# A change to a kernel

A Trainium2 kernel in Tile. Each change is traced through the code before it is run; then its result is given, and at the end why.

## The kernel

This version passes the check below.

~~~python
import math
from contextlib import ExitStack
import concourse.bass as bass
import concourse.tile as tile
from concourse import mybir
from concourse.masks import make_identity
from concourse._compat import with_exitstack
F16 = mybir.dt.float16
F32 = mybir.dt.float32
AF = mybir.ActivationFunctionType
ALU = mybir.AluOpType
AX = mybir.AxisListType
PSUM = bass.MemoryType.PSUM
DRAM = bass.MemoryType.DRAM
P = 128
XS = 16.0
WS = 256.0
KS = 64.0
QS = 16.0
PS = 4096.0
VS = 64.0
@with_exitstack
def tile_decoder(ctx: ExitStack, tc: tile.TileContext, x, cx, Wq1, bq1, Wk1, bk1, Wv1, bv1,
                 Wq, Wk, Wv, Wo, qnw, knw, rw, rb, eb, out):
    nc = tc.nc
    B, S, E = x.shape
    L = cx.shape[1]
    D1, H1 = Wq1.shape[1:]
    G1 = Wk1.shape[2]
    J1 = H1 // G1
    NC = E // P
    KVH = Wk.shape[1] // P
    G = Wq.shape[1] // Wk.shape[1]
    NQ = S // P
    NF = L // P
    REM = L - NF * P
    NT = NF + NQ + 1
    NPAIR = (NT + 1) // 2
    TL = NF // 2
    NEX = rw.shape[0]
    assert NF % 2 == 0 and NQ == 2 and 0 < REM < P and NC == 4 and G == 4 and NT == 15
    M1 = D1 * G1
    const = ctx.enter_context(tc.tile_pool(name="const", bufs=1))
    p1 = ctx.enter_context(tc.tile_pool(name="p1", bufs=1))
    p2 = ctx.enter_context(tc.tile_pool(name="p2", bufs=2))
    pst = ctx.enter_context(tc.tile_pool(name="pst", bufs=3))
    pkv = ctx.enter_context(tc.tile_pool(name="pkv", bufs=4))
    pS = ctx.enter_context(tc.tile_pool(name="pS", bufs=8))
    pP = ctx.enter_context(tc.tile_pool(name="pP", bufs=5))
    dr = ctx.enter_context(tc.tile_pool(name="dr", bufs=1, space=DRAM))
    q_ps = ctx.enter_context(tc.tile_pool(name="q_ps", bufs=2, space=PSUM))
    v_ps = ctx.enter_context(tc.tile_pool(name="v_ps", bufs=2, space=PSUM))
    k_ps = ctx.enter_context(tc.tile_pool(name="k_ps", bufs=1, space=PSUM))
    m_ps = ctx.enter_context(tc.tile_pool(name="m_ps", bufs=1, space=PSUM))
    t_ps = ctx.enter_context(tc.tile_pool(name="t_ps", bufs=2, space=PSUM))
    def tps(name):
        return t_ps.tile([P, 512], F32, tag="t", name=name)
    def split(dst_h, dst_l, src, scale):
        nc.scalar.activation(dst_h, src, AF.Copy, scale=scale)
        nc.vector.scalar_tensor_tensor(dst_l, src, scale, dst_h, ALU.mult, ALU.subtract)
    ident = const.tile([P, P], F32, name="ident")
    make_identity(nc, ident)
    lnps = const.tile([P, 1], F32, name="lnps")
    nc.gpsimd.memset(lnps, math.log(PS))
    mhalf = const.tile([P, 8], F32, name="mhalf")
    nc.gpsimd.memset(mhalf, -0.5)
    kw = const.tile([P, 2], F32, name="kw")
    nc.sync.dma_start(out=kw[:, 0:1], in_=qnw.rearrange("(p o) -> p o", o=1))
    nc.sync.dma_start(out=kw[:, 1:2], in_=knw.rearrange("(p o) -> p o", o=1))
    kwc = const.tile([P, 1], F32, name="kwc")
    nc.vector.scalar_tensor_tensor(kwc, kw[:, 0:1], KS / math.sqrt(P), kw[:, 1:2], ALU.mult, ALU.mult)
    y = [[const.tile([P, E], F32, name=f"y_{b}_{i}") for i in range(NQ)] for b in range(B)]
    W1 = const.tile([P, 2, NC, 3 * M1], F16, name="W1")
    b1 = const.tile([P, 3 * M1], F32, name="b1")
    def prep1():
        bqt = p2.tile([P, D1 * H1], F32, tag="xt", name="bqt")
        nc.sync.dma_start(out=bqt, in_=bq1.rearrange("(o d) h -> o (d h)", o=1).broadcast_to([P, D1 * H1]))
        nc.vector.tensor_reduce(b1[:, 0:M1], bqt.rearrange("p (m j) -> p m j", j=J1), AX.X, ALU.add)
        nc.sync.dma_start(out=b1[:, M1:2 * M1], in_=bk1.rearrange("(o d) h -> o (d h)", o=1).broadcast_to([P, M1]))
        nc.sync.dma_start(out=b1[:, 2 * M1:], in_=bv1.rearrange("(o d) h -> o (d h)", o=1).broadcast_to([P, M1]))
        for c in range(NC):
            wq = pst.tile([P, D1 * H1], F32, tag="st", name=f"w1q_{c}")
            nc.sync.dma_start(out=wq, in_=Wq1[c * P:(c + 1) * P].rearrange("c d h -> c (d h)"))
            wf = p2.tile([P, 3 * M1], F32, tag="w1f", name=f"w1f_{c}", bufs=1)
            nc.sync.dma_start(out=wf[:, M1:2 * M1], in_=Wk1[c * P:(c + 1) * P].rearrange("c d h -> c (d h)"))
            nc.sync.dma_start(out=wf[:, 2 * M1:], in_=Wv1[c * P:(c + 1) * P].rearrange("c d h -> c (d h)"))
            nc.vector.tensor_reduce(wf[:, 0:M1], wq.rearrange("p (m j) -> p m j", j=J1), AX.X, ALU.add)
            split(W1[:, 0, c, :], W1[:, 1, c, :], wf, WS)
    def layernorm(dst, src, name):
        st = p2.tile([P, 6], F32, tag="bnst", name=f"bnst_{name}")
        nc.vector.bn_stats(st, src)
        mv = p2.tile([P, 2], F32, tag="bnmv", name=f"bnmv_{name}")
        nc.vector.bn_aggr(mv, st)
        nc.vector.tensor_scalar(mv[:, 1:2], mv[:, 1:2], 1e-5, None, ALU.add)
        rs = p2.tile([P, 1], F32, tag="bnrs", name=f"bnrs_{name}")
        nc.gpsimd.tensor_tensor(rs, mv[:, 1:2], mhalf[:, 0:1], ALU.pow)
        nc.vector.tensor_scalar(dst, src, mv[:, 0:1], rs, ALU.subtract, ALU.mult)
    def stage1(b, i):
        n = f"{b}_{i}"
        xt = p2.tile([P, E], F32, tag="xt", name=f"xt_{n}")
        nc.sync.dma_start(out=xt, in_=x[b, i * P:(i + 1) * P, :])
        yield
        tp = tps(f"x1tp_{n}")
        for c in range(NC):
            nc.tensor.transpose(tp[:, c * P:(c + 1) * P], xt[:, c * P:(c + 1) * P], ident)
        xT = p1.tile([P, 2, NC * P], F16, tag="xT", name=f"xT_{n}")
        split(xT[:, 0, :], xT[:, 1, :], tp, XS)
        ps = k_ps.tile([P, 512], F32, tag="k", name=f"p1_{n}")
        mm3(ps[:, :3 * M1], [(xT[:, 0, c * P:(c + 1) * P], xT[:, 1, c * P:(c + 1) * P],
                              W1[:, 0, c, :], W1[:, 1, c, :]) for c in range(NC)])
        qkv = p1.tile([P, 3, M1], F32, tag="qkv", name=f"qkv_{n}")
        nc.vector.scalar_tensor_tensor(qkv.rearrange("p a m -> p (a m)"), ps[:, :3 * M1], 1.0 / (XS * WS), b1,
                                       ALU.mult, ALU.add)
        yield
        qv = qkv[:, 0, :].rearrange("p (d g) -> p d g", g=G1)
        kv = qkv[:, 1, :].rearrange("p (d g) -> p d g", g=G1)
        vv = qkv[:, 2, :].rearrange("p (e g) -> p g e", g=G1)
        DH = D1 // 2
        sc = p1.tile([P, D1, D1], F32, tag="sc", name=f"sc_{n}")
        mx = p1.tile([P, 3, D1], F32, tag="mx1", name=f"mx_{n}")
        ot = p1.tile([P, D1, G1], F32, tag="ot", name=f"ot_{n}")
        for k in range(2):
            dd = slice(k * DH, (k + 1) * DH)
            pr = pS.tile([P, DH, D1, G1], F32, tag="S", name=f"pr_{n}_{k}")
            sh = [P, DH, D1, G1]
            nc.vector.tensor_tensor(pr, qv[:, dd].unsqueeze(2).broadcast_to(sh), kv.unsqueeze(1).broadcast_to(sh), ALU.mult)
            nc.vector.tensor_reduce(sc[:, dd], pr, AX.X, ALU.add)
            yield
        nc.vector.tensor_reduce(mx[:, 0, :], sc, AX.X, ALU.max)
        nc.vector.tensor_tensor(sc, sc, mx[:, 0, :].unsqueeze(2).broadcast_to([P, D1, D1]), ALU.subtract)
        nc.scalar.activation(sc, sc, AF.Exp, scale=1.0 / math.sqrt(D1))
        nc.vector.tensor_reduce(mx[:, 1, :], sc, AX.X, ALU.add)
        nc.vector.reciprocal(mx[:, 2, :], mx[:, 1, :])
        for k in range(2):
            dd = slice(k * DH, (k + 1) * DH)
            pr = pS.tile([P, DH, G1, D1], F32, tag="S", name=f"pr2_{n}_{k}")
            sh = [P, DH, G1, D1]
            nc.gpsimd.tensor_tensor(pr, sc[:, dd].unsqueeze(2).broadcast_to(sh), vv.unsqueeze(1).broadcast_to(sh), ALU.mult)
            nc.vector.tensor_reduce(ot[:, dd], pr, AX.X, ALU.add)
            yield
        nc.vector.tensor_tensor(ot, ot, mx[:, 2, :].unsqueeze(2).broadcast_to([P, D1, G1]), ALU.mult)
        nc.vector.tensor_tensor(xt.rearrange("p (m j) -> p m j", j=J1), xt.rearrange("p (m j) -> p m j", j=J1),
                                ot.rearrange("p d g -> p (d g)").unsqueeze(2).broadcast_to([P, M1, J1]), ALU.add)
        layernorm(y[b][i], xt, f"1_{n}")
        yield
    def mm3(dst, quads, start=True, stop=True, skip=False):
        n = len(quads)
        for k, (ah, al, bh, bl) in enumerate(quads):
            nc.tensor.matmul(dst, ah, bh, start=start and k == 0, stop=False, skip_group_check=skip)
            nc.tensor.matmul(dst, ah, bl, start=False, stop=False, skip_group_check=skip)
            nc.tensor.matmul(dst, al, bh, start=False, stop=stop and k == n - 1, skip_group_check=skip)
    Wt = {}
    def wprep_kv(h):
        w = p2.tile([P, 2, NC, 2 * P], F16, tag="wkv", name=f"wkv_{h}")
        Wt["kv", h] = w
        s = pst.tile([P, NC, 2 * P], F32, tag="st", name=f"st_kv_{h}")
        nc.sync.dma_start(out=s[:, :, 0:P], in_=Wk[:, h * P:(h + 1) * P].rearrange("(c p) d -> p c d", p=P))
        nc.sync.dma_start(out=s[:, :, P:], in_=Wv[:, h * P:(h + 1) * P].rearrange("(c p) d -> p c d", p=P))
        split(w[:, 0], w[:, 1], s, WS)
    def wprep_q(h):
        w = p1.tile([P, 2, NC, G * P], F16, tag="wq", name=f"wq_{h}")
        Wt["q", h] = w
        for a in range(0, NC, 2):
            s = pst.tile([P, 2, G * P], F32, tag="st", name=f"st_q_{h}_{a}")
            nc.sync.dma_start(out=s, in_=Wq[a * P:(a + 2) * P, h * G * P:(h + 1) * G * P].rearrange("(c p) d -> p c d", p=P))
            split(w[:, 0, a:a + 2], w[:, 1, a:a + 2], s, WS)
    def wprep_o(h):
        w = p1.tile([P, 2, G, E], F16, tag="wo", name=f"wo_{h}")
        Wt["o", h] = w
        for a in range(0, G, 2):
            s = pst.tile([P, 2, E], F32, tag="st", name=f"st_o_{h}_{a}")
            r0 = (h * G + a) * P
            nc.sync.dma_start(out=s, in_=Wo[r0:r0 + 2 * P, :].rearrange("(c p) d -> p c d", p=P))
            split(w[:, 0, a:a + 2], w[:, 1, a:a + 2], s, WS)
    kvd = [[dr.tile([P, 2 * 2 * NC * P], F16, name=f"kvd_{b}_{p}") for p in range(NPAIR)] for b in range(B)]
    kvt = {}
    RW = 2 * NC * REM
    def nk(t):
        return REM if t == NT - 1 else P
    def kview(tile_, t):
        if t == NT - 1:
            return tile_[:, :RW].rearrange("p (l c k) -> p l c k", l=2, c=NC)
        o = (t % 2) * 2 * NC * P
        return tile_[:, o:o + 2 * NC * P].rearrange("p (l c k) -> p l c k", l=2, c=NC)
    def tiles_of(p):
        return [t for t in (2 * p, 2 * p + 1) if t < NT]
    src = {}
    def kv_load(u, p):
        h, b = divmod(u, B)
        kt = pkv.tile([P, 2 * 2 * NC * P], F16, tag="kv", name=f"kv_{u}_{p}")
        kvt[u, p] = kt
        w = RW if p == NPAIR - 1 else 2 * 2 * NC * P
        if h > 0:
            nc.sync.dma_start(out=kt[:, :w], in_=kvd[b][p][:, :w])
            return
        if p == TL:
            return
        s = pst.tile([P, 2, E], F32, tag="st", name=f"cst_{b}_{p}")
        src[b, p] = s
        if p == NPAIR - 1:
            nc.sync.dma_start(out=s[:REM, 0, :], in_=cx[b, NF * P:, :])
        else:
            nc.sync.dma_start(out=s, in_=cx[b, 2 * p * P:(2 * p + 2) * P, :].rearrange("(t p) e -> p t e", p=P))
    def kv_make(u, p):
        h, b = divmod(u, B)
        if h > 0:
            return
        kt = kvt[u, p]
        for t in tiles_of(p):
            k = nk(t)
            tp = tps(f"kvtp_{b}_{t}")
            for c in range(NC):
                sc = y[b][t - NF][:, c * P:(c + 1) * P] if p == TL else src[b, p][:k, t % 2, c * P:(c + 1) * P]
                nc.tensor.transpose(tp[:, c * k:(c + 1) * k], sc, ident[:k, :k])
            v = kview(kt, t)
            split(v[:, 0], v[:, 1], tp[:, :NC * k].rearrange("p (c k) -> p c k", c=NC), XS)
        w = RW if p == NPAIR - 1 else 2 * 2 * NC * P
        if KVH > 1:
            nc.sync.dma_start(out=kvd[b][p][:, :w], in_=kt[:, :w])
    KT, VT, QT = {}, {}, {}
    PW = XS * WS
    def proj_new(u):
        KT[u] = p2.tile([P, 2, NT * P], F16, tag="KT", name=f"KT_{u}")
        VT[u] = (p2.tile([P, NT, P + 1], F16, tag="Vh", name=f"Vh_{u}"),
                 p2.tile([P, NT, P], F16, tag="Vl", name=f"Vl_{u}"))
        QT[u] = p2.tile([P, 2, G, S], F16, tag="QT", name=f"QT_{u}")
        nc.gpsimd.memset(KT[u][:, :, (NT - 1) * P + REM:], 0.0)
        nc.gpsimd.memset(VT[u][0][:, :, P:], 1.0)
    def kv_proj(u, p):
        h, b = divmod(u, B)
        wkv = Wt["kv", h]
        ts_ = tiles_of(p)
        n = len(ts_)
        k = nk(ts_[0])
        ps = k_ps.tile([P, 2, 2 * P], F32, tag="k", name=f"kvp_{u}_{p}")
        for j, t in enumerate(ts_):
            v = kview(kvt[u, p], t)
            mm3(ps[:k, j, :], [(v[:, 0, c], v[:, 1, c], wkv[:, 0, c], wkv[:, 1, c]) for c in range(NC)])
        ss = p2.tile([P, 2], F32, tag="kss", name=f"kss_{u}_{p}")
        kn = p2.tile([P, 2, P], F32, tag="kn", name=f"kn_{u}_{p}")
        for j in range(n):
            nc.scalar.activation(kn[:k, j, :], ps[:k, j, 0:P], AF.Square, accum_out=ss[:k, j:j + 1])
        rk = p2.tile([P, 2], F32, tag="krk", name=f"krk_{u}_{p}")
        nc.gpsimd.tensor_scalar(ss[:k, :n], ss[:k, :n], 1.0 / P, 1e-6 * PW * PW, ALU.mult, ALU.add)
        nc.gpsimd.tensor_tensor(rk[:k, :n], ss[:k, :n], mhalf[:k, :n], ALU.pow)
        vh, vl = VT[u]
        t0 = ts_[0]
        nc.scalar.activation(vh[:k, t0:t0 + n, 0:P], ps[:k, :n, P:], AF.Copy, scale=VS / PW)
        nc.vector.scalar_tensor_tensor(vl[:k, t0:t0 + n, :], ps[:k, :n, P:], VS / PW, vh[:k, t0:t0 + n, 0:P],
                                       ALU.mult, ALU.subtract)
        nc.vector.tensor_tensor(kn[:k, :n, :], ps[:k, :n, 0:P], rk[:k, :n].unsqueeze(2).broadcast_to([k, n, P]), ALU.mult)
        tp = tps(f"ktp_{u}_{p}")
        for j in range(n):
            nc.tensor.transpose(tp[:, j * k:(j + 1) * k], kn[:k, j, :], ident[:k, :k])
        d = KT[u][:, :, t0 * P:t0 * P + n * k]
        nc.scalar.activation(d[:, 0], tp[:, :n * k], AF.Copy, scale=kwc)
        nc.vector.scalar_tensor_tensor(d[:, 1], tp[:, :n * k], kwc, d[:, 0], ALU.mult, ALU.subtract)
    def q_proj(u, i):
        h, b = divmod(u, B)
        wq = Wt["q", h]
        ps = k_ps.tile([P, G, P], F32, tag="k", name=f"qp_{u}_{i}")
        v = kview(kvt[u, TL], NF + i)
        mm3(ps.rearrange("p g d -> p (g d)"), [(v[:, 0, c], v[:, 1, c], wq[:, 0, c], wq[:, 1, c]) for c in range(NC)])
        ss = p2.tile([P, G], F32, tag="qss", name=f"qss_{u}_{i}")
        qn = p2.tile([P, G, P], F32, tag="qn", name=f"qn_{u}_{i}")
        for g in range(G):
            nc.scalar.activation(qn[:, g, :], ps[:, g, :], AF.Square, accum_out=ss[:, g:g + 1])
        rq = p2.tile([P, G], F32, tag="qrq", name=f"qrq_{u}_{i}")
        nc.gpsimd.tensor_scalar(ss, ss, 1.0 / (P * QS * QS), 1e-6 * PW * PW / (QS * QS), ALU.mult, ALU.add)
        nc.gpsimd.tensor_tensor(rq, ss, mhalf[:, :G], ALU.pow)
        nc.vector.tensor_tensor(qn, ps, rq.unsqueeze(2).broadcast_to([P, G, P]), ALU.mult)
        tp = tps(f"qtp_{u}_{i}")
        for g in range(G):
            nc.tensor.transpose(tp[:, g * P:(g + 1) * P], qn[:, g, :], ident)
        d = QT[u][:, :, :, i * P:(i + 1) * P]
        tv = tp.rearrange("p (g d) -> p g d", g=G)
        nc.scalar.copy(d[:, 0], tv)
        nc.vector.tensor_tensor(d[:, 1], tv, d[:, 0], ALU.subtract)
    CH = 4
    NCH = (NT + CH - 1) // CH
    Sc, Pc, Mx, Mb, Acc, OT = {}, {}, {}, {}, {}, {}
    ES = 1.0 / (KS * QS)
    def qk(n, p):
        u, g = divmod(n, G)
        ts_ = tiles_of(p)
        m = len(ts_)
        ps = q_ps.tile([P, 2, S], F32, tag="q", name=f"s_{n}_{p}")
        kt, qt = KT[u], QT[u]
        for j, t in enumerate(ts_):
            a = kt[:, :, t * P:(t + 1) * P]
            mm3(ps[:, j, :], [(a[:, 0], a[:, 1], qt[:, 0, g], qt[:, 1, g])])
        c, o = divmod(2 * p, CH)
        if o == 0:
            Sc[n, c] = pS.tile([P, CH, S], F32, tag="S", name=f"S_{n}_{c}")
        sv = Sc[n, c][:, o:o + m, :]
        nc.scalar.copy(sv, ps[:, :m, :])
        if p == 0:
            Mx[n] = p2.tile([P, 2, S], F32, tag="M", name=f"M_{n}")
        elif p == 1:
            nc.vector.tensor_tensor(Mx[n], ps, Sc[n, 0][:, 0:2, :], ALU.max)
        elif m == 2:
            nc.vector.tensor_tensor(Mx[n], ps, Mx[n], ALU.max)
        else:
            k = nk(NT - 1)
            nc.vector.tensor_tensor(Mx[n][:k, 0, :], ps[:k, 0, :], Mx[n][:k, 0, :], ALU.max)
    def qmax(n):
        M = Mx.pop(n)
        nc.vector.tensor_tensor(M[:, 0, :], M[:, 0, :], M[:, 1, :], ALU.max)
        mp = m_ps.tile([P, 2, S], F32, tag="m", name=f"mp_{n}")
        for i in range(NQ):
            nc.tensor.transpose(mp[:, 0, i * P:(i + 1) * P], M[:, 0, i * P:(i + 1) * P], ident)
        m = p2.tile([P, NQ], F32, tag="mq", name=f"mq_{n}")
        nc.vector.tensor_reduce(m, mp[:, 0, :].rearrange("p (i k) -> p i k", i=NQ), AX.X, ALU.max)
        for i in range(NQ):
            nc.tensor.transpose(mp[:, 1, i * P:(i + 1) * P], m[:, i:i + 1].broadcast_to([P, P]), ident)
        Mb[n] = mp
    def soft(n, c):
        s = Sc.pop((n, c))
        m = min(CH, NT - c * CH)
        sv = s[:, :m, :]
        nc.vector.tensor_tensor(sv, sv, Mb[n][:, 1, :].unsqueeze(1).broadcast_to([P, m, S]), ALU.subtract)
        pt = pP.tile([P, 2, CH, S], F16, tag="P", name=f"P_{n}_{c}")
        Pc[n, c] = pt
        nc.scalar.activation(pt[:, 0, :m, :], sv, AF.Exp, bias=lnps, scale=ES)
        nc.scalar.activation(sv, sv, AF.Exp, bias=lnps, scale=ES)
        nc.gpsimd.tensor_tensor(pt[:, 1, :m, :], sv, pt[:, 0, :m, :], ALU.subtract)
    def pv(n, t):
        u, g = divmod(n, G)
        vh, vl = VT[u]
        c, o = divmod(t, CH)
        pt = Pc[n, c]
        if t == 0:
            Acc[n] = v_ps.tile([P, 2, 2 * P], F32, tag="v", name=f"o_{n}")
        k = nk(t)
        for i in range(NQ):
            a = Acc[n][:, i, :]
            ph = pt[:k, 0, o, i * P:(i + 1) * P]
            pl = pt[:k, 1, o, i * P:(i + 1) * P]
            nc.tensor.matmul(a[:, :P + 1], ph, vh[:k, t, :], start=t == 0 and i == 0, stop=False, skip_group_check=True)
            nc.tensor.matmul(a[:, :P], ph, vl[:k, t, :], start=False, stop=False, skip_group_check=True)
            nc.tensor.matmul(a[:, :P + 1], pl, vh[:k, t, :], start=False, stop=t == NT - 1 and i == NQ - 1,
                             skip_group_check=True)
    def oevac(n):
        u, g = divmod(n, G)
        a = Acc.pop(n)
        rl = p2.tile([P, NQ], F32, tag="rl", name=f"rl_{n}")
        nc.vector.reciprocal(rl, a[:, :, P])
        o = p2.tile([P, NQ, P], F32, tag="o", name=f"on_{n}")
        nc.vector.tensor_tensor(o, a[:, :, :P], rl.unsqueeze(2).broadcast_to([P, NQ, P]), ALU.mult)
        tp = tps(f"otp_{n}")
        for i in range(NQ):
            nc.tensor.transpose(tp[:, i * P:(i + 1) * P], o[:, i, :], ident)
        if g == 0:
            OT[u] = p2.tile([P, 2, G, S], F16, tag="OT", name=f"OT_{u}")
        d = OT[u]
        nc.scalar.copy(d[:, 0, g, :], tp[:, :S])
        nc.vector.tensor_tensor(d[:, 1, g, :], tp[:, :S], d[:, 0, g, :], ALU.subtract)
    def wout(u, i):
        h, b = divmod(u, B)
        wo = Wt["o", h]
        d = OT[u]
        ps = tps(f"wo_{u}_{i}")
        mm3(ps, [(d[:, 0, g, i * P:(i + 1) * P], d[:, 1, g, i * P:(i + 1) * P], wo[:, 0, g], wo[:, 1, g]) for g in range(G)])
        nc.vector.scalar_tensor_tensor(y[b][i], ps, 1.0 / (VS * WS), y[b][i], ALU.mult, ALU.add)
    rwT = const.tile([P, NC, NEX], F32, name="rwT")
    rbb = const.tile([P, NEX], F32, name="rbb")
    ebt = const.tile([NEX, E], F32, name="ebt")
    def prep3():
        nc.sync.dma_start(out=rbb, in_=rb.rearrange("(o e) -> o e", o=1).broadcast_to([P, NEX]))
        nc.sync.dma_start(out=ebt, in_=eb)
        r = p2.tile([NEX, E], F32, tag="xt", name="rw_in")
        nc.sync.dma_start(out=r, in_=rw)
        tp = tps("rwtp")
        for c in range(NC):
            nc.tensor.transpose(tp[:, c * NEX:(c + 1) * NEX], r[:, c * P:(c + 1) * P], ident[:NEX, :NEX])
        nc.vector.tensor_copy(rwT.rearrange("p c e -> p (c e)"), tp[:, :NC * NEX])
    def stage3(b, i):
        n = f"{b}_{i}"
        x2 = p2.tile([P, E], F32, tag="xt", name=f"x2_{n}")
        layernorm(x2, y[b][i], f"2_{n}")
        tp = tps(f"x2tp_{n}")
        for c in range(NC):
            nc.tensor.transpose(tp[:, c * P:(c + 1) * P], x2[:, c * P:(c + 1) * P], ident)
        xT = p1.tile([P, NC, P], F32, tag="xT", name=f"x2T_{n}")
        nc.scalar.copy(xT.rearrange("p c k -> p (c k)"), tp)
        yield
        lp = tps(f"lg_{n}")
        for c in range(NC):
            nc.tensor.matmul(lp[:, :NEX], xT[:, c, :], rwT[:, c, :], start=c == 0, stop=c == NC - 1)
        w = p1.tile([P, 2, NEX], F32, tag="ew", name=f"ew_{n}")
        v = p1.tile([P, 16], F32, tag="ev", name=f"ev_{n}")
        nc.vector.tensor_tensor(w[:, 0], lp[:, :NEX], rbb, ALU.add)
        nc.vector.tensor_reduce(v[:, 8:9], w[:, 0], AX.X, ALU.max, negate=True)
        nc.scalar.activation(w[:, 0], w[:, 0], AF.Exp, bias=v[:, 8:9], accum_out=v[:, 9:10])
        nc.vector.reciprocal(v[:, 10:11], v[:, 9:10])
        nc.vector.tensor_scalar(w[:, 0], w[:, 0], v[:, 10:11], None, ALU.mult)
        nc.vector.max(v[:, 0:8], w[:, 0])
        nc.vector.match_replace(w[:, 1], v[:, 0:8], w[:, 0], 0.0)
        nc.vector.tensor_tensor(w[:, 1], w[:, 0], w[:, 1], ALU.subtract)
        nc.vector.tensor_reduce(v[:, 11:12], v[:, 0:8], AX.X, ALU.add)
        nc.vector.tensor_scalar(v[:, 12:13], v[:, 11:12], 1.0, None, ALU.add)
        yield
        wp = tps(f"wt_{n}")
        nc.tensor.transpose(wp[:NEX, :P], w[:, 1], ident)
        wT = p1.tile([NEX, P], F32, tag="ewT", name=f"ewT_{n}")
        nc.vector.tensor_copy(wT, wp[:NEX, :P])
        bp = tps(f"bm_{n}")
        nc.tensor.matmul(bp, wT, ebt, start=True, stop=True)
        nc.vector.scalar_tensor_tensor(x2, x2, v[:, 12:13], bp, ALU.mult, ALU.add)
        layernorm(x2, x2, f"3_{n}")
        nc.sync.dma_start(out=out[b, i * P:(i + 1) * P, :], in_=x2)
        yield
    work = []
    def at(pos, f, *a):
        work.append((pos, len(work), lambda: f(*a)))
    def spread(lo, hi, gen, parts):
        for k in range(parts):
            work.append((lo + (hi - lo) * k / parts, len(work), lambda: next(gen, None)))
    U = KVH * B
    at(-30, prep1)
    at(-29, wprep_kv, 0)
    at(-28, wprep_q, 0)
    at(2.7, wprep_o, 0)
    at(-6, prep3)
    for b in range(B):
        for i in range(NQ):
            lo = 2 * i + (-10 if b == 0 else 4 * (b - 2))
            spread(lo, lo + 2, stage1(b, i), 7)
    for h in range(1, KVH):
        at(4 * B * h - 7, wprep_kv, h)
        at(4 * B * h - 6, wprep_q, h)
        at(4 * B * h + 2.7, wprep_o, h)
    for u in range(U):
        h, b = divmod(u, B)
        t0 = 4 * (u - 1)
        at(t0 - 0.01, proj_new, u)
        order = [p for p in range(NPAIR) if p != TL]
        steps = [("kv", p) for p in order]
        lat = [("kv", TL), ("q", 0), ("q", 1)]
        steps = steps + lat if u == 0 else lat + steps
        for k, (what, v) in enumerate(steps):
            pos = t0 + 4.0 * k / len(steps)
            if what == "kv":
                at(pos - 0.8, kv_load, u, v)
                at(pos - 0.2 if h == 0 else pos, kv_make, u, v)
                at(pos, kv_proj, u, v)
            else:
                at(pos, q_proj, u, v)
        for g in range(G):
            n = 4 * u + g
            for p in range(NPAIR):
                at(n + p / NPAIR + 0.001, qk, n, p)
            at(n + 1.0, qmax, n)
            for c in range(NCH):
                at(n + 1.05 + 0.25 * c, soft, n, c)
            for t in range(NT):
                at(n + 1.7 + t / NT, pv, n, t)
            at(n + 2.72, oevac, n)
        for i in range(NQ):
            at(4 * u + 6.1 + 0.5 * i, wout, u, i)
            if h == KVH - 1:
                spread(4 * u + 7.2 + i, 4 * u + 8.2 + i, stage3(b, i), 4)
    for _, _, f in sorted(work, key=lambda w: w[:2]):
        f()
_INS = ['x', 'ctx_4096', 'L0_attn_Wq', 'L0_attn_bq', 'L0_attn_Wk', 'L0_attn_bk', 'L0_attn_Wv', 'L0_attn_bv',
        'L0_xattn_Wq', 'L0_xattn_Wk', 'L0_xattn_Wv', 'L0_xattn_Wo', 'L0_xattn_q_norm_w', 'L0_xattn_k_norm_w',
        'L0_ffn_router_weight', 'L0_ffn_router_bias', 'L0_ffn_expert_bias']
def kernel(**inputs):
    import numpy as _np
    import concourse.bacc as _bacc
    import concourse.tile as _tile
    from concourse import mybir as _mybir
    from concourse.bass_utils import run_bass_kernel_spmd as _run
    nc = _bacc.Bacc("TRN2", target_bir_lowering=False, num_devices=1)
    arrays, args = {}, []
    for name in _INS:
        a = _np.ascontiguousarray(inputs[name])
        arrays[f"in_{name}_dram"] = a
        args.append(nc.dram_tensor(f"in_{name}_dram", a.shape, _mybir.dt.from_np(a.dtype), kind="ExternalInput").ap())
    outs = [(inputs["x"].shape, "float32")]
    for i, (shape, dtype) in enumerate(outs):
        dt = _mybir.dt.from_np(_np.dtype(dtype))
        args.append(nc.dram_tensor(f"out_{i}_dram", shape, dt, kind="ExternalOutput").ap())
    with _tile.TileContext(nc) as tc:
        tile_decoder(tc, *args)
    r = _run(nc, [arrays], core_ids=[0])
    return r.results[0]["out_0_dram"]
~~~

## The check

Each version is built for the chip and then run in the instruction-level simulator with its race detector on. The run must end, and the outputs must be finite and agree with the reference within bounds. A version can fail by a data race, a semaphore race, a deadlock, NaN or inf, wrong values, a read of memory that it has not written, or a refusal by the build. The simulator fills memory that was never written with NaN and refuses most reads of bytes that still belong to an earlier tile. Tile gives a tile its slot at its first write; tiles of one tag take their slots in the order in which the code first writes them, while other ready work may be reordered; a deadlock over slots is found when the kernel is built. The race detector takes semaphore waits and drains, with what follows from them, as order. Queue order serves between TensorE's matmuls and transposes, except in the row-tile case below; on another engine it does not order a compute instruction's write after an earlier compute instruction's read, whatever the distance. It also counts as data races, when nothing orders them, two engines on one PSUM bank and 32-partition quadrant, reads included; two matmuls from different row tiles of one tiling mode into one bank and quadrant; and two Pool instructions in which different Q7 cores both read or both write the same 16 partitions, the cores being counted from each operand's start partition. A wait on an engine's compute instruction covers its earlier compute instructions. Most reads of SBUF or PSUM bytes last written under another tensor's name are refused, padding included.

## Change 1, to the kernel above

~~~diff
--- before.py
+++ after.py
@@ -17,6 +17,7 @@
 WS = 256.0
 KS = 64.0
 QS = 16.0
+CFG = dict(TN=0.25, TD=0.5, T1=0.12, T2=0.25, TPV=1.95, TO=0.3, TS=0.02, TSD=0.2, q=2, v=1, k=1, m=1, t=2, S=8, P=5, VR=19, S1=1.5, S3=0.1, WQ0=-15, U0=-37, U1=-15, LP=4, LQ=3, SP=3.8, TW=1.0, tl=True, uni='qkt', u=6)
 PS = 4096.0
 VS = 64.0
 @with_exitstack
@@ -45,19 +46,21 @@
     p2 = ctx.enter_context(tc.tile_pool(name="p2", bufs=2))
     pst = ctx.enter_context(tc.tile_pool(name="pst", bufs=3))
     pkv = ctx.enter_context(tc.tile_pool(name="pkv", bufs=4))
-    pS = ctx.enter_context(tc.tile_pool(name="pS", bufs=8))
-    pP = ctx.enter_context(tc.tile_pool(name="pP", bufs=5))
+    pS = ctx.enter_context(tc.tile_pool(name="pS", bufs=CFG["S"]))
+    pP = ctx.enter_context(tc.tile_pool(name="pP", bufs=CFG["P"]))
     dr = ctx.enter_context(tc.tile_pool(name="dr", bufs=1, space=DRAM))
-    q_ps = ctx.enter_context(tc.tile_pool(name="q_ps", bufs=2, space=PSUM))
-    v_ps = ctx.enter_context(tc.tile_pool(name="v_ps", bufs=2, space=PSUM))
-    k_ps = ctx.enter_context(tc.tile_pool(name="k_ps", bufs=1, space=PSUM))
-    m_ps = ctx.enter_context(tc.tile_pool(name="m_ps", bufs=1, space=PSUM))
-    t_ps = ctx.enter_context(tc.tile_pool(name="t_ps", bufs=2, space=PSUM))
+    if CFG["uni"]:
+        upool = ctx.enter_context(tc.tile_pool(name="u_ps", bufs=CFG["u"], space=PSUM))
+    q_ps = upool if "q" in CFG["uni"] else ctx.enter_context(tc.tile_pool(name="q_ps", bufs=CFG["q"], space=PSUM))
+    v_ps = upool if "v" in CFG["uni"] else ctx.enter_context(tc.tile_pool(name="v_ps", bufs=CFG["v"], space=PSUM))
+    k_ps = upool if "k" in CFG["uni"] else ctx.enter_context(tc.tile_pool(name="k_ps", bufs=CFG["k"], space=PSUM))
+    m_ps = upool if "m" in CFG["uni"] else ctx.enter_context(tc.tile_pool(name="m_ps", bufs=CFG["m"], space=PSUM))
+    t_ps = upool if "t" in CFG["uni"] else ctx.enter_context(tc.tile_pool(name="t_ps", bufs=CFG["t"], space=PSUM))
     def tps(name):
-        return t_ps.tile([P, 512], F32, tag="t", name=name)
-    def split(dst_h, dst_l, src, scale):
+        return t_ps.tile([P, 512], F32, tag=("u" if "t" in CFG["uni"] else "t"), name=name)
+    def split(dst_h, dst_l, src, scale, eng=None):
         nc.scalar.activation(dst_h, src, AF.Copy, scale=scale)
-        nc.vector.scalar_tensor_tensor(dst_l, src, scale, dst_h, ALU.mult, ALU.subtract)
+        (eng or nc.vector).scalar_tensor_tensor(dst_l, src, scale, dst_h, ALU.mult, ALU.subtract)
     ident = const.tile([P, P], F32, name="ident")
     make_identity(nc, ident)
     lnps = const.tile([P, 1], F32, name="lnps")
@@ -78,14 +81,18 @@
         nc.vector.tensor_reduce(b1[:, 0:M1], bqt.rearrange("p (m j) -> p m j", j=J1), AX.X, ALU.add)
         nc.sync.dma_start(out=b1[:, M1:2 * M1], in_=bk1.rearrange("(o d) h -> o (d h)", o=1).broadcast_to([P, M1]))
         nc.sync.dma_start(out=b1[:, 2 * M1:], in_=bv1.rearrange("(o d) h -> o (d h)", o=1).broadcast_to([P, M1]))
-        for c in range(NC):
-            wq = pst.tile([P, D1 * H1], F32, tag="st", name=f"w1q_{c}")
-            nc.sync.dma_start(out=wq, in_=Wq1[c * P:(c + 1) * P].rearrange("c d h -> c (d h)"))
-            wf = p2.tile([P, 3 * M1], F32, tag="w1f", name=f"w1f_{c}", bufs=1)
-            nc.sync.dma_start(out=wf[:, M1:2 * M1], in_=Wk1[c * P:(c + 1) * P].rearrange("c d h -> c (d h)"))
-            nc.sync.dma_start(out=wf[:, 2 * M1:], in_=Wv1[c * P:(c + 1) * P].rearrange("c d h -> c (d h)"))
-            nc.vector.tensor_reduce(wf[:, 0:M1], wq.rearrange("p (m j) -> p m j", j=J1), AX.X, ALU.add)
-            split(W1[:, 0, c, :], W1[:, 1, c, :], wf, WS)
+        wf = pst.tile([P, 2, NC, M1], F32, tag="st", name="w1kv")
+        nc.sync.dma_start(out=wf[:, 0], in_=Wk1.rearrange("(c p) d h -> p c (d h)", p=P))
+        nc.sync.dma_start(out=wf[:, 1], in_=Wv1.rearrange("(c p) d h -> p c (d h)", p=P))
+        for j in range(2):
+            o = (1 + j) * M1
+            split(W1[:, 0, :, o:o + M1], W1[:, 1, :, o:o + M1], wf[:, j], WS)
+        for c in range(0, NC, 2):
+            wq = pst.tile([P, 2, D1 * H1], F32, tag="st", name=f"w1q_{c}")
+            nc.sync.dma_start(out=wq, in_=Wq1[c * P:(c + 2) * P].rearrange("(c p) d h -> p c (d h)", p=P))
+            wf = p2.tile([P, 2, M1], F32, tag="w1f", name=f"w1f_{c}", bufs=1)
+            nc.vector.tensor_reduce(wf, wq.rearrange("p c (m j) -> p c m j", j=J1), AX.X, ALU.add)
+            split(W1[:, 0, c:c + 2, 0:M1], W1[:, 1, c:c + 2, 0:M1], wf, WS)
     def layernorm(dst, src, name):
         st = p2.tile([P, 6], F32, tag="bnst", name=f"bnst_{name}")
         nc.vector.bn_stats(st, src)
@@ -105,7 +112,7 @@
             nc.tensor.transpose(tp[:, c * P:(c + 1) * P], xt[:, c * P:(c + 1) * P], ident)
         xT = p1.tile([P, 2, NC * P], F16, tag="xT", name=f"xT_{n}")
         split(xT[:, 0, :], xT[:, 1, :], tp, XS)
-        ps = k_ps.tile([P, 512], F32, tag="k", name=f"p1_{n}")
+        ps = k_ps.tile([P, 512], F32, tag=("u" if "k" in CFG["uni"] else "k"), name=f"p1_{n}")
         mm3(ps[:, :3 * M1], [(xT[:, 0, c * P:(c + 1) * P], xT[:, 1, c * P:(c + 1) * P],
                               W1[:, 0, c, :], W1[:, 1, c, :]) for c in range(NC)])
         qkv = p1.tile([P, 3, M1], F32, tag="qkv", name=f"qkv_{n}")
@@ -123,7 +130,7 @@
             dd = slice(k * DH, (k + 1) * DH)
             pr = pS.tile([P, DH, D1, G1], F32, tag="S", name=f"pr_{n}_{k}")
             sh = [P, DH, D1, G1]
-            nc.vector.tensor_tensor(pr, qv[:, dd].unsqueeze(2).broadcast_to(sh), kv.unsqueeze(1).broadcast_to(sh), ALU.mult)
+            (nc.vector if b == 0 and k == 0 else nc.gpsimd).tensor_tensor(pr, qv[:, dd].unsqueeze(2).broadcast_to(sh), kv.unsqueeze(1).broadcast_to(sh), ALU.mult)
             nc.vector.tensor_reduce(sc[:, dd], pr, AX.X, ALU.add)
             yield
         nc.vector.tensor_reduce(mx[:, 0, :], sc, AX.X, ALU.max)
@@ -218,37 +225,52 @@
         if KVH > 1:
             nc.sync.dma_start(out=kvd[b][p][:, :w], in_=kt[:, :w])
     KT, VT, QT = {}, {}, {}
+    kns, qns = {}, {}
     PW = XS * WS
+    kring = [const.tile([P, 2, NT * P], F16, name=f"KT_{i}") for i in range(2)]
+    for i in range(2):
+        nc.gpsimd.memset(kring[i][:, :, (NT - 1) * P + REM:], 0.0)
+    VR = CFG["VR"]
+    vring = [(const.tile([P, 2, P + 2], F16, name=f"Vh_{i}"), const.tile([P, 2, P], F16, name=f"Vl_{i}")) for i in range(VR)]
+    for i in range(VR):
+        nc.gpsimd.memset(vring[i][0][:, :, P:P + 1], 1.0)
+    vcount = [0]
     def proj_new(u):
-        KT[u] = p2.tile([P, 2, NT * P], F16, tag="KT", name=f"KT_{u}")
-        VT[u] = (p2.tile([P, NT, P + 1], F16, tag="Vh", name=f"Vh_{u}"),
-                 p2.tile([P, NT, P], F16, tag="Vl", name=f"Vl_{u}"))
+        KT[u] = kring[u % 2]
         QT[u] = p2.tile([P, 2, G, S], F16, tag="QT", name=f"QT_{u}")
-        nc.gpsimd.memset(KT[u][:, :, (NT - 1) * P + REM:], 0.0)
-        nc.gpsimd.memset(VT[u][0][:, :, P:], 1.0)
     def kv_proj(u, p):
         h, b = divmod(u, B)
         wkv = Wt["kv", h]
         ts_ = tiles_of(p)
         n = len(ts_)
         k = nk(ts_[0])
-        ps = k_ps.tile([P, 2, 2 * P], F32, tag="k", name=f"kvp_{u}_{p}")
+        ps = k_ps.tile([P, 2, 2 * P], F32, tag=("u" if "k" in CFG["uni"] else "k"), name=f"kvp_{u}_{p}")
         for j, t in enumerate(ts_):
             v = kview(kvt[u, p], t)
             mm3(ps[:k, j, :], [(v[:, 0, c], v[:, 1, c], wkv[:, 0, c], wkv[:, 1, c]) for c in range(NC)])
         ss = p2.tile([P, 2], F32, tag="kss", name=f"kss_{u}_{p}")
-        kn = p2.tile([P, 2, P], F32, tag="kn", name=f"kn_{u}_{p}")
+        kn = p2.tile([P, 2, P], F32, tag="kn", name=f"kn_{u}_{p}", bufs=3)
         for j in range(n):
             nc.scalar.activation(kn[:k, j, :], ps[:k, j, 0:P], AF.Square, accum_out=ss[:k, j:j + 1])
         rk = p2.tile([P, 2], F32, tag="krk", name=f"krk_{u}_{p}")
         nc.gpsimd.tensor_scalar(ss[:k, :n], ss[:k, :n], 1.0 / P, 1e-6 * PW * PW, ALU.mult, ALU.add)
         nc.gpsimd.tensor_tensor(rk[:k, :n], ss[:k, :n], mhalf[:k, :n], ALU.pow)
-        vh, vl = VT[u]
-        t0 = ts_[0]
-        nc.scalar.activation(vh[:k, t0:t0 + n, 0:P], ps[:k, :n, P:], AF.Copy, scale=VS / PW)
-        nc.vector.scalar_tensor_tensor(vl[:k, t0:t0 + n, :], ps[:k, :n, P:], VS / PW, vh[:k, t0:t0 + n, 0:P],
+        vh, vl = VT[u, p] = vring[vcount[0] % VR]
+        vcount[0] += 1
+        nc.scalar.activation(vh[:k, :n, 0:P], ps[:k, :n, P:], AF.Copy, scale=VS / PW)
+        nc.vector.scalar_tensor_tensor(vl[:k, :n, :], ps[:k, :n, P:], VS / PW, vh[:k, :n, 0:P],
                                        ALU.mult, ALU.subtract)
+        kns[u, p] = (kn, rk, ps)
+    def kv_n(u, p):
+        kn, rk, ps = kns[u, p]
+        ts_ = tiles_of(p)
+        n, k = len(ts_), nk(ts_[0])
         nc.vector.tensor_tensor(kn[:k, :n, :], ps[:k, :n, 0:P], rk[:k, :n].unsqueeze(2).broadcast_to([k, n, P]), ALU.mult)
+    def kv_tr(u, p):
+        done.add(("k", u, p))
+        kn = kns.pop((u, p))[0]
+        ts_ = tiles_of(p)
+        n, k, t0 = len(ts_), nk(ts_[0]), ts_[0]
         tp = tps(f"ktp_{u}_{p}")
         for j in range(n):
             nc.tensor.transpose(tp[:, j * k:(j + 1) * k], kn[:k, j, :], ident[:k, :k])
@@ -258,7 +280,7 @@
     def q_proj(u, i):
         h, b = divmod(u, B)
         wq = Wt["q", h]
-        ps = k_ps.tile([P, G, P], F32, tag="k", name=f"qp_{u}_{i}")
+        ps = k_ps.tile([P, G, P], F32, tag=("u" if "k" in CFG["uni"] else "k"), name=f"qp_{u}_{i}")
         v = kview(kvt[u, TL], NF + i)
         mm3(ps.rearrange("p g d -> p (g d)"), [(v[:, 0, c], v[:, 1, c], wq[:, 0, c], wq[:, 1, c]) for c in range(NC)])
         ss = p2.tile([P, G], F32, tag="qss", name=f"qss_{u}_{i}")
@@ -268,7 +290,13 @@
         rq = p2.tile([P, G], F32, tag="qrq", name=f"qrq_{u}_{i}")
         nc.gpsimd.tensor_scalar(ss, ss, 1.0 / (P * QS * QS), 1e-6 * PW * PW / (QS * QS), ALU.mult, ALU.add)
         nc.gpsimd.tensor_tensor(rq, ss, mhalf[:, :G], ALU.pow)
+        qns[u, i] = (qn, rq, ps)
+    def q_n(u, i):
+        qn, rq, ps = qns[u, i]
         nc.vector.tensor_tensor(qn, ps, rq.unsqueeze(2).broadcast_to([P, G, P]), ALU.mult)
+    def q_tr(u, i):
+        done.add(("q", u, i))
+        qn = qns.pop((u, i))[0]
         tp = tps(f"qtp_{u}_{i}")
         for g in range(G):
             nc.tensor.transpose(tp[:, g * P:(g + 1) * P], qn[:, g, :], ident)
@@ -278,13 +306,15 @@
         nc.vector.tensor_tensor(d[:, 1], tv, d[:, 0], ALU.subtract)
     CH = 4
     NCH = (NT + CH - 1) // CH
-    Sc, Pc, Mx, Mb, Acc, OT = {}, {}, {}, {}, {}, {}
+    Sc, Pc, Mx, Mb, Acc, Ont, OT = {}, {}, {}, {}, {}, {}, {}
     ES = 1.0 / (KS * QS)
+    done = set()
     def qk(n, p):
         u, g = divmod(n, G)
+        assert {("k", u, p), ("q", u, 0), ("q", u, 1)} <= done
         ts_ = tiles_of(p)
         m = len(ts_)
-        ps = q_ps.tile([P, 2, S], F32, tag="q", name=f"s_{n}_{p}")
+        ps = q_ps.tile([P, 2, S], F32, tag=("u" if "q" in CFG["uni"] else "q"), name=f"s_{n}_{p}")
         kt, qt = KT[u], QT[u]
         for j, t in enumerate(ts_):
             a = kt[:, :, t * P:(t + 1) * P]
@@ -304,13 +334,18 @@
             k = nk(NT - 1)
             nc.vector.tensor_tensor(Mx[n][:k, 0, :], ps[:k, 0, :], Mx[n][:k, 0, :], ALU.max)
     def qmax(n):
+        M = Mx[n]
+        nc.vector.tensor_tensor(M[:, 0, :], M[:, 0, :], M[:, 1, :], ALU.max)
+    def qmax_t(n):
         M = Mx.pop(n)
-        nc.vector.tensor_tensor(M[:, 0, :], M[:, 0, :], M[:, 1, :], ALU.max)
-        mp = m_ps.tile([P, 2, S], F32, tag="m", name=f"mp_{n}")
+        mp = m_ps.tile([P, 2, S], F32, tag=("u" if "m" in CFG["uni"] else "m"), name=f"mp_{n}")
         for i in range(NQ):
             nc.tensor.transpose(mp[:, 0, i * P:(i + 1) * P], M[:, 0, i * P:(i + 1) * P], ident)
         m = p2.tile([P, NQ], F32, tag="mq", name=f"mq_{n}")
         nc.vector.tensor_reduce(m, mp[:, 0, :].rearrange("p (i k) -> p i k", i=NQ), AX.X, ALU.max)
+        Mb[n] = (mp, m)
+    def qmax_b(n):
+        mp, m = Mb[n]
         for i in range(NQ):
             nc.tensor.transpose(mp[:, 1, i * P:(i + 1) * P], m[:, i:i + 1].broadcast_to([P, P]), ident)
         Mb[n] = mp
@@ -326,19 +361,20 @@
         nc.gpsimd.tensor_tensor(pt[:, 1, :m, :], sv, pt[:, 0, :m, :], ALU.subtract)
     def pv(n, t):
         u, g = divmod(n, G)
-        vh, vl = VT[u]
+        vh, vl = VT[u, t // 2]
+        v1, v0 = vh[:, t % 2, 0:P + 1], vl[:, t % 2, :]
         c, o = divmod(t, CH)
         pt = Pc[n, c]
         if t == 0:
-            Acc[n] = v_ps.tile([P, 2, 2 * P], F32, tag="v", name=f"o_{n}")
+            Acc[n] = v_ps.tile([P, 2, 2 * P], F32, tag=("u" if "v" in CFG["uni"] else "v"), name=f"o_{n}")
         k = nk(t)
         for i in range(NQ):
             a = Acc[n][:, i, :]
             ph = pt[:k, 0, o, i * P:(i + 1) * P]
             pl = pt[:k, 1, o, i * P:(i + 1) * P]
-            nc.tensor.matmul(a[:, :P + 1], ph, vh[:k, t, :], start=t == 0 and i == 0, stop=False, skip_group_check=True)
-            nc.tensor.matmul(a[:, :P], ph, vl[:k, t, :], start=False, stop=False, skip_group_check=True)
-            nc.tensor.matmul(a[:, :P + 1], pl, vh[:k, t, :], start=False, stop=t == NT - 1 and i == NQ - 1,
+            nc.tensor.matmul(a[:, :P + 1], ph, v1[:k], start=t == 0 and i == 0, stop=False, skip_group_check=True)
+            nc.tensor.matmul(a[:, :P], ph, v0[:k], start=False, stop=False, skip_group_check=True)
+            nc.tensor.matmul(a[:, :P + 1], pl, v1[:k], start=False, stop=t == NT - 1 and i == NQ - 1,
                              skip_group_check=True)
     def oevac(n):
         u, g = divmod(n, G)
@@ -347,20 +383,22 @@
         nc.vector.reciprocal(rl, a[:, :, P])
         o = p2.tile([P, NQ, P], F32, tag="o", name=f"on_{n}")
         nc.vector.tensor_tensor(o, a[:, :, :P], rl.unsqueeze(2).broadcast_to([P, NQ, P]), ALU.mult)
+        Ont[n] = o
+    def o_tr(n):
+        u, g = divmod(n, G)
+        o = Ont.pop(n)
         tp = tps(f"otp_{n}")
         for i in range(NQ):
             nc.tensor.transpose(tp[:, i * P:(i + 1) * P], o[:, i, :], ident)
-        if g == 0:
-            OT[u] = p2.tile([P, 2, G, S], F16, tag="OT", name=f"OT_{u}")
-        d = OT[u]
-        nc.scalar.copy(d[:, 0, g, :], tp[:, :S])
-        nc.vector.tensor_tensor(d[:, 1, g, :], tp[:, :S], d[:, 0, g, :], ALU.subtract)
+        d = OT[n] = p2.tile([P, 2, S], F16, tag="OT", name=f"OT_{n}", bufs=6)
+        nc.scalar.copy(d[:, 0, :], tp[:, :S])
+        nc.vector.tensor_tensor(d[:, 1, :], tp[:, :S], d[:, 0, :], ALU.subtract)
     def wout(u, i):
         h, b = divmod(u, B)
         wo = Wt["o", h]
-        d = OT[u]
+        d = [OT[4 * u + g] for g in range(G)]
         ps = tps(f"wo_{u}_{i}")
-        mm3(ps, [(d[:, 0, g, i * P:(i + 1) * P], d[:, 1, g, i * P:(i + 1) * P], wo[:, 0, g], wo[:, 1, g]) for g in range(G)])
+        mm3(ps, [(d[g][:, 0, i * P:(i + 1) * P], d[g][:, 1, i * P:(i + 1) * P], wo[:, 0, g], wo[:, 1, g]) for g in range(G)])
         nc.vector.scalar_tensor_tensor(y[b][i], ps, 1.0 / (VS * WS), y[b][i], ALU.mult, ALU.add)
     rwT = const.tile([P, NC, NEX], F32, name="rwT")
     rbb = const.tile([P, NEX], F32, name="rbb")
@@ -387,8 +425,8 @@
         lp = tps(f"lg_{n}")
         for c in range(NC):
             nc.tensor.matmul(lp[:, :NEX], xT[:, c, :], rwT[:, c, :], start=c == 0, stop=c == NC - 1)
-        w = p1.tile([P, 2, NEX], F32, tag="ew", name=f"ew_{n}")
-        v = p1.tile([P, 16], F32, tag="ev", name=f"ev_{n}")
+        w = p1.tile([P, 2, NEX], F32, tag="ew", name=f"ew_{n}", bufs=2)
+        v = p1.tile([P, 16], F32, tag="ev", name=f"ev_{n}", bufs=2)
         nc.vector.tensor_tensor(w[:, 0], lp[:, :NEX], rbb, ALU.add)
         nc.vector.tensor_reduce(v[:, 8:9], w[:, 0], AX.X, ALU.max, negate=True)
         nc.scalar.activation(w[:, 0], w[:, 0], AF.Exp, bias=v[:, 8:9], accum_out=v[:, 9:10])
@@ -402,7 +440,7 @@
         yield
         wp = tps(f"wt_{n}")
         nc.tensor.transpose(wp[:NEX, :P], w[:, 1], ident)
-        wT = p1.tile([NEX, P], F32, tag="ewT", name=f"ewT_{n}")
+        wT = p1.tile([NEX, P], F32, tag="ewT", name=f"ewT_{n}", bufs=2)
         nc.vector.tensor_copy(wT, wp[:NEX, :P])
         bp = tps(f"bm_{n}")
         nc.tensor.matmul(bp, wT, ebt, start=True, stop=True)
@@ -417,15 +455,16 @@
         for k in range(parts):
             work.append((lo + (hi - lo) * k / parts, len(work), lambda: next(gen, None)))
     U = KVH * B
-    at(-30, prep1)
-    at(-29, wprep_kv, 0)
-    at(-28, wprep_q, 0)
+    T1, T2, TPV, TO, TS, TSD = [CFG[k] for k in ("T1", "T2", "TPV", "TO", "TS", "TSD")]
+    at(-41, wprep_kv, 0)
+    at(-39, prep1)
+    at(CFG["WQ0"], wprep_q, 0)
     at(2.7, wprep_o, 0)
-    at(-6, prep3)
+    at(30, prep3)
     for b in range(B):
         for i in range(NQ):
-            lo = 2 * i + (-10 if b == 0 else 4 * (b - 2))
-            spread(lo, lo + 2, stage1(b, i), 7)
+            lo = -38 + i * 8 if b == 0 else 4 * (b - 1) - CFG["S1"] + 1.6 * i
+            spread(lo, lo + (8 if b == 0 else 1.6), stage1(b, i), 7)
     for h in range(1, KVH):
         at(4 * B * h - 7, wprep_kv, h)
         at(4 * B * h - 6, wprep_q, h)
@@ -433,33 +472,43 @@
     for u in range(U):
         h, b = divmod(u, B)
         t0 = 4 * (u - 1)
-        at(t0 - 0.01, proj_new, u)
+        at(-41 if u == 0 else t0 - 0.01, proj_new, u)
         order = [p for p in range(NPAIR) if p != TL]
         steps = [("kv", p) for p in order]
         lat = [("kv", TL), ("q", 0), ("q", 1)]
-        steps = steps + lat if u == 0 else lat + steps
+        z = len(steps) if u == 0 else CFG["LP"] if h == 0 else CFG["LQ"]
+        steps = steps[:z] + lat + steps[z:]
         for k, (what, v) in enumerate(steps):
-            pos = t0 + 4.0 * k / len(steps)
+            pos = t0 + CFG["SP"] * k / len(steps)
+            if u == 0:
+                pos = CFG["U0"] + (CFG["U1"] - CFG["U0"]) * k / 8 if k < 9 else -4 + k * 0.1
             if what == "kv":
-                at(pos - 0.8, kv_load, u, v)
+                at(-40 if u == 0 and k == 0 else pos - 0.8, kv_load, u, v)
                 at(pos - 0.2 if h == 0 else pos, kv_make, u, v)
                 at(pos, kv_proj, u, v)
+                at(min(pos + CFG["TN"], 4 * u - 0.006), kv_n, u, v)
+                at(min(pos + CFG["TD"], 4 * u - 0.005), kv_tr, u, v)
             else:
                 at(pos, q_proj, u, v)
+                at(min(pos + CFG["TN"], 4 * u - 0.006), q_n, u, v)
+                at(min(pos + CFG["TD"], 4 * u - 0.005), q_tr, u, v)
         for g in range(G):
             n = 4 * u + g
             for p in range(NPAIR):
                 at(n + p / NPAIR + 0.001, qk, n, p)
             at(n + 1.0, qmax, n)
+            at(n + 1.0 + T1, qmax_t, n)
+            at(n + 1.0 + T2, qmax_b, n)
             for c in range(NCH):
-                at(n + 1.05 + 0.25 * c, soft, n, c)
+                at(n + 1.0 + T2 + TS + TSD * c, soft, n, c)
             for t in range(NT):
-                at(n + 1.7 + t / NT, pv, n, t)
-            at(n + 2.72, oevac, n)
+                at(n + TPV + t / NT, pv, n, t)
+            at(n + TPV + 1.02, oevac, n)
+            at(n + TPV + 1.02 + TO, o_tr, n)
         for i in range(NQ):
-            at(4 * u + 6.1 + 0.5 * i, wout, u, i)
+            at(4 * u + 4.05 + TPV + TO + CFG["TW"] + 0.5 * i, wout, u, i)
             if h == KVH - 1:
-                spread(4 * u + 7.2 + i, 4 * u + 8.2 + i, stage3(b, i), 4)
+                spread(4 * u + 7.6 + CFG["S3"] * i, 4 * u + 8.6 + CFG["S3"] * i, stage3(b, i), 4)
     for _, _, f in sorted(work, key=lambda w: w[:2]):
         f()
 _INS = ['x', 'ctx_4096', 'L0_attn_Wq', 'L0_attn_bq', 'L0_attn_Wk', 'L0_attn_bk', 'L0_attn_Wv', 'L0_attn_bv',
@@ -481,7 +530,7 @@
     for i, (shape, dtype) in enumerate(outs):
         dt = _mybir.dt.from_np(_np.dtype(dtype))
         args.append(nc.dram_tensor(f"out_{i}_dram", shape, dt, kind="ExternalOutput").ap())
-    with _tile.TileContext(nc) as tc:
+    with _tile.TileContext(nc, schedule_with_timeline_sim=CFG["tl"]) as tc:
         tile_decoder(tc, *args)
     r = _run(nc, [arrays], core_ids=[0])
     return r.results[0]["out_0_dram"]
~~~

### Trace

1. The diff, hunk by hunk.
- `CFG`: constants. `uni='qkt'`, `u=6`, `v=1`, `m=1`, `VR=19`.
- Pools: `q_ps`, `k_ps` and `t_ps` become `upool` (tag "u", 6 bufs); `v_ps` drops to 1; `split` gains an unused `eng`.
- `prep1`: K/V weights in one "st" tile `[P,2,NC,M1]`; Q weights two chunks per "st" tile; "w1f" shrinks.
- `stage1`: tag "u"; the first `pr` product moves to GpSimd except for b=0, k=0.
- `kring` (2 const tiles) and `vring` (19 pairs of const tiles) replace tags KT, Vh, Vl; their memsets run once.
- `kv_proj` splits into `kv_proj`, `kv_n`, `kv_tr`; "kn" gets 3 bufs. `q_proj` splits likewise; "qn" keeps 2.
- `qk`: an assert on `done`; tag "u".
- `qmax` splits into `qmax`, `qmax_t`, `qmax_b`.
- `pv` reads `VT[u, t // 2]`.
- `oevac` splits off `o_tr`; OT becomes one tile per n, 6 bufs; `wout` follows.
- `stage3`: ew, ev, ewT get 2 bufs.
- Schedule positions change; `prep3` moves to 30; `schedule_with_timeline_sim=True`.

2. PSUM. Before: 2+2+1+1+2 = 8 banks. After: 6 + v 1 + m 1 = 8. Each "u" tile is 512 fp32, one 2 KiB bank; the Trainium skill, "PSUM — Partial Sum Buffer", gives 8 such banks per partition. It fits exactly.

3. SBUF growth, bytes per partition.
- KT: `2*15*128*2` = 7680, two copies before and after.
- V before: Vh 15·129·2 = 3870 and Vl 3840, times 2 = 15420. After: (520 + 512)·19 = 19608, or (544 + 512)·19 = 20064 with 32-byte padding. Growth up to 4644.
- OT: 2·4096 = 8192 becomes 6·1024 = 6144, a saving of 2048.
- kn: +1024. ew, ev, ewT: +8·NEX + 64 + 512. w1f: 12·M1 becomes 8·M1.
- "st": `wq` doubles to 8·D1·H1. The residual add views `xt` as M1·J1 = D1·H1 = E = 512, so 4096 bytes, equal to the existing size. `wf` is 32·M1 with 3·M1 ≤ 512; it may raise the tag a little.

Net growth is about 4 to 5 KiB. Large items: pS 32 KiB or more, pP 20, pkv 16, pst 12, wq+wo 16, wkv 8, QT 8, KT 15, V 20, OT 6, M/qn/xt 12, kn+o 5, y 4·B, W1 up to 8, xT, sc, ebt, ident and b1 about 7. That is about 185 + 4·B KiB. B, M1 and D1 are not printed, so the total cannot be closed against roughly 208 KiB usable. Space remains a risk.

4. `prep1` coverage. j=0 writes columns M1:2M1, j=1 writes 2M1:3M1, for all c. c=0 and c=2 write 0:M1 for chunks 0–1 and 2–3. The reduce maps `[P,2,M1,J1]` to `[P,2,M1]`. All of W1 is written at −39, before `stage1` at −38. "st" order: st_kv_0 (−41), cst (−40), w1kv, w1q_0 (−39). w1q_0 needs the slot of st_kv_0, whose split is already emitted. w1q_2 finds the w1kv slot released by its splits while cst waits for `kv_make` at −37.2. No cycle.

5. GpSimd product. Operands `qv`, `kv`, `pr` lie in SBUF, start at partition 0 and span 128 partitions, so each core keeps its own 16. The patterns have three free dims with a stride-0 broadcast, which fits the 4-D operand layout. `qkv` comes from VectorE and Tile orders it. Its Pool neighbours also start at partition 0.

6. Ordering for u=0: pos = −37 + 2.75k for k<9. KV(TL) is k=7, pos −17.75, `kv_make` at −17.95. `stage1(0,1)` runs −30 to −22; its seventh `next` at −30 + 48/7 = −23.1 performs the layernorm (seven yields: 1+1+2+2+1). So `y[0]` is written first. q0 sits at −15.0, equal to `WQ0`; `wprep_q` was appended earlier and sorts first. q1 sits at −3.1.

7. Ordering for u=b≥1, h=0. t0 = 4(b−1); `lat` starts at k=4, `kv_make` at t0 + 1.52 − 0.2 = t0 + 1.32. `stage1(b,1)` starts at t0 + 0.1, last part at t0 + 0.1 + 1.6·6/7 = t0 + 1.471. That is after t0 + 1.32. The question: does `kv_make` read `y[b][1]` before the layernorm writes it?

8. Count check of step 7. `steps` has 7 + 3 = 10 entries; z = LP = 4 for h=0, so ("kv", TL) has index 4; pos = t0 + 3.8·4/10 = t0 + 1.52. `spread` places part k at lo + 1.6·k/7, with lo = 4(b−1) − 1.5 + 1.6 = t0 + 0.1. Parts: k=0 DMA (0.1), k=1 projection (0.329), k=2,3 scores (0.557, 0.786), k=4 softmax and first pr2 (1.014), k=5 second pr2 (1.243), k=6 `layernorm(y[b][i], xt, ...)` (1.471). The count holds.

`kv_make(u, TL)` at t0 + 1.32 loops over `tiles_of(6)` = [12, 13], since NT=15 gives NF=12 and TL=6. For t=13 it transposes `y[b][t - NF]` = `y[b][1]`. No earlier line writes that const tile. Tile tracks dependencies from access history in trace order, so the read gets no wait on the later layernorm; the layernorm becomes a write after this read. In the passing code the last part lay at 4(b−2) + 2 + 12/7 = t0 − 0.29, before `kv_make` at t0 − 0.2; the change reverses that. `y[b][0]` is done at t0 − 0.13 and is safe.

9. Does b≥1 exist? The input shapes are not printed. The schedule carries a separate branch for b>0, and `LP` applies only to u>0 with h=0, which needs B≥2. With B≥2 the transpose reads never-written bytes of `y_1_1` on every schedule.

10. Remaining places, briefly.
- `vring`: 8 pairs per u; unit u is read until 4u+5.9, unit u+2 starts writing at 4u+4 and needs 16 + about 5 entries by 5.9. Pair allocations at t0 + 0.38k: k=0,1,2 (u+2) take fresh entries 16–18; k=3 at 4u+5.14 (TL for h>0) reuses u's first entry, p=0, last read at 5.02. k=4 or later reuses p=1 after 5.15. Safe by trace order.
- `kring`: unit u+2 writes from 4u+4.5, after the last `qk` at 4u+3.876.
- "m" with one buf: last `soft(n)` at n+1.87, `qmax_t(n+1)` at n+2.12.
- "v" with one buf: `pv(n+1,0)` at n+2.95 precedes `oevac(n)` at n+2.97 in trace order. They run on different engines, and `oevac` needs only `pv(n,14)` at n+2.88. No cycle is forced.
- OT: six bufs; `wout(u,1)` at 4u+7.8, OT[4u+6] first written at 4u+9.27; OT[4u+4] at 7.27 is the fifth live tile.
- The assert in `qk`: last step pos t0 + 3.42, `kv_tr` at t0 + 3.92, before 4u.
- `prep3` at 30 must precede the first `stage3` at 4(KVH−1)B + 7.6, which needs (KVH−1)·B ≥ 6; the shapes are not printed.

11. Weighing. The certain fault is the transpose of `y[b][1]` in `kv_make` at t0 + 1.32, ahead of its first write at t0 + 1.47, given B≥2. It is a read of unwritten memory. The build could refuse a read of a tile that has no slot yet, or run out of SBUF, and the simulator could pass NaN through into K, V and Q instead of refusing; those rank below. The forecast is a failure by a read of never-written memory.

Verdict before the run: it reads memory that it has not written, or goes out of bounds (chance of passing: 12 in 100).

### Result

The version produced NaN or inf.

~~~text
NonfiniteError: kvtp_1_13_1308 has 65536 nan elements, 100%
~~~

## Trying a fix

Steps 7 and 8 found this fault. `kvtp_1_13` is batch 1, tile 13, the transpose of `y[1][1]`; 65536 elements are 128 by 512, the whole tile. The repair must put the layernorm of `stage1(b, 1)` before `kv_make`. The same slip stands at `wout(u, 1)`, 4u+7.8, against `stage3(b, 1)`, 4u+7.7, and possibly at `prep3`.

~~~diff
--- before.py
+++ after.py
@@ -18,5 +18,5 @@
 KS = 64.0
 QS = 16.0
-CFG = dict(TN=0.25, TD=0.5, T1=0.12, T2=0.25, TPV=1.95, TO=0.3, TS=0.02, TSD=0.2, q=2, v=1, k=1, m=1, t=2, S=8, P=5, VR=19, S1=1.5, S3=0.1, WQ0=-15, U0=-37, U1=-15, LP=4, LQ=3, SP=3.8, TW=1.0, tl=True, uni='qkt', u=6)
+CFG = dict(TN=0.25, TD=0.5, T1=0.12, T2=0.25, TPV=1.95, TO=0.3, TS=0.02, TSD=0.2, q=2, v=1, k=1, m=1, t=2, S=8, P=5, VR=19, S1=1.9, S3=0.3, WQ0=-15, U0=-37, U1=-15, LP=4, LQ=3, SP=3.8, TW=1.0, tl=True, uni='qkt', u=6)
 PS = 4096.0
 VS = 64.0
@@ -461,5 +461,5 @@
     at(CFG["WQ0"], wprep_q, 0)
     at(2.7, wprep_o, 0)
-    at(30, prep3)
+    at(min(30, 4 * B * (KVH - 1) + 7.5), prep3)
     for b in range(B):
         for i in range(NQ):
~~~

With `S1=1.9` the last part of `stage1(b, 1)` falls at t0+1.07, before `kv_make` at t0+1.32. With `S3=0.3` `stage3(b, 1)` starts at 4u+7.9, after `wout(u, 1)` at 4u+7.8. The `min` keeps `prep3` before the first `stage3` for any B and KVH. No tile grows and the build had got through, so space should hold. Left over: a slot cycle from the moved positions, or a Pool or PSUM race that the NaN hid. Chance of passing: 80 in 100.

The patched version passed the check.

The run confirms that the patched version passes; it was not run on a chip. The patch cures the fault by moving `layernorm` ahead of the transpose. It gives up a little placement: `stage1` for b≥1 lies 0.4 earlier, and the two `stage3` generators start 0.3 apart instead of 0.1. `S3=0.3` and the `min` for `prep3` rest on recounted positions, and no run tested either alone. The printed code shows no further place to mend.

## Why change 1 failed

Tile draws its waits from the order in which accesses are traced, so a read traced before the first write of a const tile gets no wait on it. The simulator refuses most reads of bytes that still belong to an earlier tile. Memory that was never written holds NaN fill, and here that passed through the transpose into PSUM, where the NaN was reported.

In the passing kernel the same lines were protected by position alone: layernorm at t0 − 0.29, `kv_make` at t0 − 0.2.

A chip would be harmed too (not run): K, V and Q for those 128 rows would come from unrelated SBUF bytes.

The trace in hindsight. Steps 7 and 8 reached the real cause. Step 11 misjudged the report: "the simulator could pass NaN through" was ranked below, and it is what happened.

Step 10 recounts correctly in the places it lists. For example, pair 0 holds t=0 and 1, so its last read lies at 4u + 4.95 + 1/15 = 4u + 5.02, before its `vring` entry is rewritten at 4u + 5.14. It leaves out `wout(u, 1)` against the first part of `stage3(b, 1)`. There the read of `y[b][1]` comes before the last update; since that tile is already written, the code points to wrong values and not to NaN. No run showed this separately.

Steps 3, 9 and the `prep3` line rested on unprinted shapes. The failing run settles B≥2 and that SBUF and PSUM fit. Whether `prep3` at 30 came too late stays open, because the patched version bounds it for every shape.

To carry over. When a change moves the positions of a sorted work list in a Tile kernel, recompute for each loop index the position of a tile's writes against its reads, including the first and last `next` of a spread generator. A read traced before the first write of a const tile gets no wait and, where it is a TensorE transpose's as here, passes on the NaN fill in the simulator; a read traced before a later update returns the older value.
